# A change to a kernel

A Trainium2 kernel in raw Bass. Each change is traced through the code before it is run; then its result is given, and at the end why.

## The inputs

From the reference program:

~~~python
kernel_name = 'mk_recurrent_d2_jaxref_r8_ce2b8d'
~~~

The reference program's inputs, by name, type and shape:

~~~text
L0_attn_x: float32 [4, 1024, 256]
L0_attn_Wq: float32 [256, 256]
L0_attn_bq: float32 [256]
L0_attn_Bq: float32 [16, 256]
L0_attn_Aq: float32 [256, 16]
L0_attn_Wk: float32 [256, 256]
L0_attn_bk: float32 [256]
L0_attn_Bk: float32 [16, 256]
L0_attn_Ak: float32 [256, 16]
L0_attn_Wv: float32 [256, 256]
L0_attn_bv: float32 [256]
L0_attn_Bv: float32 [16, 256]
L0_attn_Av: float32 [256, 16]
L0_attn_Wo: float32 [256, 256]
L0_attn_bo: float32 [256]
L0_attn_Bo: float32 [16, 256]
L0_attn_Ao: float32 [256, 16]
L0_ffn_gate_w: float32 [32, 256]
L0_ffn_gate_bias: float32 [32]
L0_ffn_fc1_w: float32 [128, 256]
L0_ffn_fc2_w: float32 [256, 128]
L0_ffn_w1: float32 [32, 128, 128]
L0_ffn_w2: float32 [32, 128, 128]
L0_ffn_shared_up_w: float32 [512, 256]
L0_ffn_shared_down_w: float32 [256, 512]
L1_attn_Wq: float32 [2048, 256]
L1_attn_Wk: float32 [2048, 256]
L1_attn_Wv: float32 [2048, 256]
L1_attn_Wo: float32 [256, 2048]
L1_attn_bo: float32 [256]
L1_ffn_w1: float32 [704, 256]
L1_ffn_w2: float32 [704, 256]
L1_ffn_w3: float32 [256, 704]
~~~

## The kernel

This version passes the check below. Parts that the changes do not touch are left out, as marked.

~~~python
from contextlib import ExitStack
import numpy as np
import concourse.bass as bass
from concourse import mybir
F32 = mybir.dt.float32
FR = mybir.dt.float32r
BF16 = mybir.dt.bfloat16
ALU = mybir.AluOpType
ACT = mybir.ActivationFunctionType
AX = mybir.AxisListType
B, L, D = 4, 1024, 256
NTOK = B * L
CH = 512
NCH = NTOK // CH
E = 32
# ... lines 16 to 19 left out
NP, NQ = 16, 8
NTURN = B * NP
ACT_TURNS = (0, 1, 2, 3)
class Waits:
    def __init__(self, e):
        self.e, self.met = e, {}
    def wait_ge(self, sem, value):
        if value > self.met.get(id(sem), 0):
            self.e.wait_ge(sem, value)
            self.met[id(sem)] = value
class Psum:
    def __init__(self, nc, ctx):
        self.ps = ctx.enter_context(nc.psum_tensor("ps", [128, 8, 512], F32))
        self.full = [ctx.enter_context(nc.semaphore(f"bank{i}_full")) for i in range(8)]
        self.free = [ctx.enter_context(nc.semaphore(f"bank{i}_free")) for i in range(8)]
        self.fills, self.frees, self.at, self.need = [0] * 8, [0] * 8, {}, {}
        self.owner = [[(f, 0)] for f in self.free]
    def stage(self):
        self.at, self.need = {}, {}
        return self
    def take(self, step, *banks, fills=True, also=(), by=None):
        i = banks[0]
        self.fills[i] += fills
        self.frees[i] += by is None
        self.at[step] = (i, self.fills[i], self.frees[i])
        self.need[step] = list(dict.fromkeys(f for j in banks for f in self.owner[j]))
        for j in banks:
            self.owner[j] = [by or (self.free[i], self.frees[i]), *also]
    def ap(self, step):
        return self.ps[:, self.at[step][0], :]
    def pair(self, step):
        i = self.at[step][0]
        return self.ps[:, i:i + 2, :]
# ... lines 53 to 56 left out
    def filled(self, step):
        i, n, _ = self.at[step]
        return self.full[i], n
# ... lines 60 to 71 left out
def mm3(e, out, lh, ll, rh, rl, first, last):
    e.matmul(out, lh, rh, start=first, stop=False)
    e.matmul(out, lh, rl, start=False, stop=False)
    return e.matmul(out, ll, rh, start=False, stop=last)
def scope(nc, ctx, tag):
    def sem(name):
        return ctx.enter_context(nc.semaphore(f"{tag}_{name}"))
    def sb(name, shape, dt=F32):
# ... lines 80 to 86 stand in the diff
        for h in range(2 if m == 0 else 1):
            for a in range(2):
                for r in range(3):
                    rows = slice(64 * a + 16 * r, 64 * a + 16 * r + 16)
                    src = X["qk"][m, parts[r], g * 64:(g + 1) * 64, b * L:(b + 1) * L].rearrange(
                        "(p a d) t -> a d p t", p=2, a=2)[a]
                    if m:
                        e.dma_start(k[rows, :, :].bitcast(F32), src).then_inc(k_in, 16)
                    else:
                        e.dma_start(q[rows, h, :, :].bitcast(F32), src[:, :, h * CH:(h + 1) * CH]).then_inc(q_in[h], 16)
def load_values(e, X, b, c, v, v_in):
    r = b * L + c * 128
    e.dma_start(v.rearrange("p h d -> p (h d)"), X["v"][r:r + 128, :]).then_inc(v_in, 16)
def load_ones(e, one, k, ones_in):
# ... lines 101 to 115 stand in the diff
    w.wait_ge(*P.filled(s))
    w.wait_ge(M["nm_ready"], kh - 2)
    e.tensor_reduce(M["mx"][kh % 3][:, :, jt, h], P.pair(s), AX.X, ALU.max, negate=True).then_inc(P.free_sem(s), 1)
# ... lines 119 to 125 stand in the diff
                    ALU.min).then_inc(M["nm_ready"], 1)
def turn_rows(e, w, P, s, M):
    n = s[1]
    w.wait_ge(M["nm_ready"], n + 1)
    e.transpose(P.ap(s)[0:16, 0:128], M["nm"][n % 3][:, :], M["ident"][:, :]).then_inc(P.full_sem(s), 1)
def split_rows(e, w, P, s, M):
    n = s[1]
# ... lines 133 to 152 stand in the diff
    p += [("turn", 0, 0), ("turn", 0, 1), ("gate", 0), ("latent", 0), ("gate_turn", 0), ("groups", 0),
          ("w_shared",), ("w_experts", 0), ("shared", 0, 0), ("chosen", 0), ("shared", 0, 1), ("eight", 0),
          ("shared", 0, 2), ("weigh", 0), ("shared", 0, 3), ("qk", 0, 0), ("qk", 0, 1), ("qk_rest", 0, 0)]
    begun = {0: [("values", 0, 0)], 1: [("qk_rest", 0, 1), ("qk", 0, 2)], 2: [("values", 0, 1), ("w_experts", 1)],
             3: [("qk_rest", 0, 2), ("qk", 0, 3)], 5: [("qk_rest", 0, 3)], 10: [("w_experts", 2)],
             18: [("w_experts", 3)]}
    plan = {0: [("sums",)], 2: [("begin",)], 4: [("turn", 0)], 5: [("turn", 1)], 6: [("gate",)], 7: [("latent",)],
            8: [("gate_turn",)], 9: [("groups",)], 10: [("qk", 0)], 12: [("qk_rest", 0), ("chosen",)],
# ... lines 161 to 167 stand in the diff
            p.append(("load", c + 2))
        p += [("up", c, 0), ("up", c, 1)]
        for e in range(E):
            if c:
                p += [(s[0], c - 1, *s[1:]) for s in tail.get(e, [])]
                if c == NCH - 1 and e in (6, 16):
                    p.append(("ahead", e // 16))
            else:
                p += begun.get(e, [])
            if c + 1 < NCH:
# ... lines 178 to 196 stand in the diff
        sem, sb = scope(nc, ctx, "f")
        ident = M["ident"]
        xt = [M["xt"][:, i, :, :] for i in range(2)]
# ... lines 200 to 203 left out
        xh = [M["xh"][:, :, i * CH:(i + 1) * CH] for i in range(2)]
        xl = [M["xl"][:, :, i * CH:(i + 1) * CH] for i in range(2)]
# ... lines 206 to 228 left out
        r_s = hs[0][:, 0:2, :]
        r_1 = [hs[i][:, j:j + 2, :].rearrange("p a b -> p (a b)").rearrange("p (e o) -> p e o", e=8)
               for i, j in ((0, 2), (1, 0), (1, 2), (1, 0))]
# ... lines 232 to 257 stand in the diff
        w_in, b_in, s_in, e_in = sem("w_in"), sem("b_in"), sem("s_in"), sem("e_in")
        w1_in = [sem(f"w1_in{i}") for i in range(4)]
        aa_out = [sem(f"aa_out{i}") for i in range(2)]
        va_out = sem("va_out")
        half_set, ones_set, one_set = sem("half_set"), sem("ones_set"), sem("one_set")
        var_ready, rstd_ready, xn_ready, xh_ready = sem("var"), sem("rstd"), sem("xn"), sem("xh")
# ... lines 264 to 270 left out
        def sync(e):
            w = Waits(e)
            for s in plan:
                k, c = s[0], s[1] if len(s) > 1 else 0
                if k == "load":
                    if c >= 2:
                        w.wait_ge(*P.emptied(("turn", c - 2, 1)))
# ... lines 278 to 304 left out
                elif k == "qk_rest":
                    n, h, m = s[2] // 2, s[2] % 2, 4 * c + s[2]
                    w.wait_ge(*P.emptied(("qk", c, s[2])))
                    dst = X["qk"][n, :, h * 128:(h + 1) * 128, c * CH:(c + 1) * CH].rearrange("s p t -> p s t")
                    e.dma_start(dst, aa[m % 2][:, :, :].bitcast(F32)).then_inc(aa_out[m % 2], 16)
                elif k == "values":
                    w.wait_ge(*P.emptied(s))
                    dst = X["v"][c * CH + s[2] * 256:c * CH + (s[2] + 1) * 256, :].rearrange("(i p) f -> p i f", p=128)
                    e.dma_start(dst, va[:, :, :, :].rearrange("p i h d -> p i (h d)")).then_inc(va_out, 16)
                elif k == "ahead":
                    if c:
                        w.wait_ge(*P.filled(("up", NCH - 1, 15)))
                    else:
                        w.wait_ge(*P.filled(("values", NCH - 1, 1)))
                        w.wait_ge(*P.filled(("shared", NCH - 1, 3)))
                    for i in range(2):
                        w.wait_ge(aa_out[i], 16 * 2 * NCH)
                    w.wait_ge(va_out, 16 * 2 * NCH)
# ... lines 323 to 334 stand in the diff
            e.memset(M["one"][:, :].bitcast(F32), 1.0).then_inc(one_set, 1)
            for s in plan:
                k, c = s[0], s[1] if len(s) > 1 else 0
                if k == "sums":
                    w.wait_ge(half_set, 1)
                    w.wait_ge(var_ready, c + 1)
                    e.tensor_tensor(rstd[c % 2][:, :], var[c % 2][:, :], M["half"][:, 0:4],
                                    ALU.pow).then_inc(rstd_ready, 1)
        def scalar(e):
            w = Waits(e)
            def high(n, dst, src):
                e.activation(dst, src, ACT.Copy).then_inc(w_high, 1)
            for s in plan:
# ... lines 348 to 364 left out
                elif k == "turn":
# ... lines 366 to 368 left out
                    e.activation(xh[c % 2][:, s[2], :], P.ap(s), ACT.Copy).then_inc(xh_ready, 1)
                elif k == "gate":
                    w.wait_ge(*P.filled(s))
                    if c:
                        w.wait_ge(*P.emptied(("gate_turn", c - 1)))
                    e.activation(scT[:, :], P.ap(s)[0:E, :], ACT.Sigmoid).then_inc(P.free_sem(s), 1)
                elif k == "latent":
                    w.wait_ge(*P.filled(s))
                    if c >= 2:
                        w.wait_ge(*P.filled(("up", c - 2, E - 1)))
                    e.activation(lh[c % 2][:, :], P.ap(s), ACT.Copy).then_inc(xh_ready, 1)
                elif k == "qk":
# ... lines 381 to 383 left out
                    w.wait_ge(aa_out[m % 2], 16 * (m // 2))
                    e.activation(aa[m % 2][:, 0, :], P.ap(s), ACT.Identity,
                                 bias=M["bqk"][:, n, h:h + 1]).then_inc(aa_high, 1)
                elif k == "shared":
# ... lines 388 to 393 left out
                    if c >= 2:
                        w.wait_ge(*P.filled(("mix", c - 2, 1)))
                    e.activation(hs[c % 2][:, s[2], :], rl[u % 2][:, :], ACT.Square).then_inc(hs_ready, 1)
                elif k == "up":
# ... lines 398 to 402 left out
                    if d >= 4:
                        w.wait_ge(*P.filled(("down", (d - 4) // E, (d - 4) % E)))
# ... lines 405 to 407 left out
                elif k == "tail_turn":
                    w.wait_ge(*P.filled(s))
                    if c:
                        w.wait_ge(*P.filled(("mix", c - 1, 1)))
                    e.activation(yT[:, :], P.ap(s), ACT.Copy).then_inc(P.free_sem(s), 1)
                elif k == "mix":
                    w.wait_ge(*P.filled(s))
                    if c or s[2]:
                        w.wait_ge(*P.emptied(("mix", c, 0) if s[2] else ("mix", c - 1, 1)))
# ... lines 417 to 428 left out
        def tensor(e):
# ... lines 430 to 435 left out
            def mix_up(s, i):
# ... lines 437 to 443 left out
            for s in plan:
# ... lines 445 to 459 left out
                elif k == "gate":
                    w.wait_ge(*P.emptied(("turn", c, 0)))
                    w.wait_ge(*P.emptied(("turn", c, 1)))
                    w.wait_ge(w_low, LOW["gate"])
                    three(s, "wg", 0, 0, slice(0, 128), c)
                elif k == "gate_turn":
                    w.wait_ge(*P.emptied(("gate", c)))
# ... lines 467 to 469 left out
                elif k == "latent":
                    w.wait_ge(w_low, LOW["latent"])
                    three(s, "wf", 0, 0, slice(0, 128), c)
                elif k == "qk":
                    n, h = s[2] // 2, s[2] % 2
                    w.wait_ge(w_low, LOW["qk"[n]])
# ... lines 476 to 484 left out
                elif k == "shared":
                    w.wait_ge(w_low, LOW["shared"])
                    three(s, "ws", 0, 0, slice(s[2] * 128, (s[2] + 1) * 128), c)
                elif k == "up":
                    w.wait_ge(*P.emptied(("latent", c)))
# ... lines 490 to 501 left out
                elif k == "tail_turn":
                    w.wait_ge(*P.emptied(("down", c, E - 1)))
# ... lines 504 to 506 left out
                elif k == "mix" and c < NCH - 1:
                    w.wait_ge(hs_ready, 4 * (c + 1))
                    w.wait_ge(*P.emptied(("tail_turn", c)))
# ... lines 510 to 513 left out
                elif k == "mix_up":
                    mix = ("mix", c, s[2])
                    for ready in P.all_before(mix):
                        w.wait_ge(*ready)
                    w.wait_ge(hs_ready, 4 * (c + 1))
                    mix_up(mix, s[3])
                elif k == "mix_end":
                    mix = ("mix", c, s[2])
                    w.wait_ge(*P.emptied(("tail_turn", c)))
                    for i in range(2):
# ... lines 524 to 530 stand in the diff
            w = Waits(e)
            own = 0
            def mine(ins):
                nonlocal own
# ... lines 535 to 537 left out
            def low(dst, src, high, n):
                w.wait_ge(w_high, n)
                e.tensor_tensor(dst, src, high.bitcast(F32), ALU.subtract).then_inc(w_low, 1)
            e.memset(M["half"][:, :], -0.5).then_inc(half_set, 1)
            for s in plan:
                k, c = s[0], s[1] if len(s) > 1 else 0
                if k == "sums":
# ... lines 545 to 553 left out
                    e.tensor_scalar(var[i2][:, :], mv[i2][:, :, 1], EPS, None, ALU.add).then_inc(var_ready, 1)
# ... lines 555 to 569 left out
                elif k == "w_lora":
                    n, h = c, s[2]
                    dst = folded[n][:, h, :]
                    w.wait_ge(*P.filled(s))
                    e.scalar_tensor_tensor(out=dst, in0=P.ap(s)[:, 0:256], scalar=0.5, in1=dst, op0=ALU.mult,
                                           op1=ALU.add).then_inc(P.free_sem(s), 1)
                    if n == 0:
                        w.wait_ge(*P.emptied(s))
                        e.tensor_scalar(dst, dst, 0.25, None, ALU.mult).then_inc(w_scaled, 1)
# ... lines 579 to 596 left out
                elif k == "gate_turn":
                    w.wait_ge(*P.filled(s))
                    e.tensor_copy(sc[:, :, :], P.ap(s)[:, 0:4 * E].rearrange("p (i e) -> p i e",
                                                                            e=E)).then_inc(P.free_sem(s), 1)
# ... lines 601 to 616 left out
                elif k == "groups":
                    w.wait_ge(b_in, 96)
                    w.wait_ge(*P.emptied(("gate_turn", c)))
# ... lines 620 to 681 left out
                elif k == "down":
# ... lines 683 to 685 left out
                    if s[2] == 0 and c >= 2:
                        w.wait_ge(*P.filled(("tail_turn", c - 2)))
                    for i in range(4):
# ... lines 689 to 692 left out
                        else:
                            w.wait_ge(*(P.emptied(("down", c, s[2] - 1)) if i == 3 else (y_done, 3 * (d - 1) + i + 1)))
# ... lines 695 to 708 left out
        for s in plan:
            if s[0] in ("turn", "latent"):
                split[s] = len(split) + 1
        weights_of = {}
        M["half_done"] = [P.filled(("mix", NCH - 1, 1)), P.emptied(("mix", NCH - 1, 1))]
        block.sync(sync)
        block.gpsimd(pool)
        block.scalar(scalar)
        block.tensor(tensor)
        block.vector(vector)
# ... lines 719 to 745 stand in the diff
        p += ahead(2 * i + 1)
        if i + 1 < 16 * units:
            p.append(("score", i + 1, 0))
        if c:
            p.append(("pv", i - 1, 1))
        if side and (2 <= c <= 5 or c and i >= 16 * units - 8):
# ... lines 752 to 766 left out
def first_attention(nc, block, A, M, X):
    with ExitStack() as ctx:
        sem, sb = scope(nc, ctx, "a")
        ident = M["ident"]
        plan = first_attention_plan()
        P = M["banks"].stage()
        n_max = n_score = 0
        last = None
        for s in plan:
# ... lines 776 to 784 left out
            elif s[0] == "last":
                last = 0
# ... lines 787 to 793 left out
        pv_at = {s[1:]: i + 1 for i, s in enumerate(s for s in plan if s[0] == "pv")}
        qs, ks = M["qs"], M["ks"]
        va, vb = sb("v0", [128, 4, H0, 32]), sb("v1", [128, 8, H0, 32])
        vs = [M["v0"] + [va[:, c, :, :] for c in range(4)], [vb[:, c, :, :] for c in range(8)]]
        pt = [sb(f"pt{i}", [128, CH]) for i in range(12)]
        oT = [sb(f"oT{i}", [128, 4, L]) for i in range(2)]
        rc = [sb(f"rc{i}", [128, 16]) for i in range(2)]
        av = [sb(f"av{i}", [128, 256]) for i in range(2)]
# ... lines 802 to 829 stand in the diff
                    e.dma_start(raw[:, :, :], A[("f1T", "f2T")[n]].rearrange("(c p) o -> p c o",
                                                                               p=128)).then_inc(raw_in, 16)
                elif k == "load_v":
                    if n >= 2:
                        w.wait_ge(pv_done, pv_at[64 * (n - 1) - 1, 1])
# ... lines 835 to 844 stand in the diff
                w.wait_ge(*done)
            for x in M["fq"]:
                e.memset(x[:, :, FF:768].bitcast(F32), 0.0)
            e.memset(ones[:, :], 1.0).then_inc(gate_set, 1)
            e.memset(size[:, :], 0.0).then_inc(gate_set, 1)
            for s in plan:
                k, n = s[0], s[-1]
                if s[:2] == ("weights", "round"):
                    x, y = raw[:, :, :], M["fq"][n][:, :, 0:FF]
                    w.wait_ge(*P.emptied(("weights", "sum", n)))
# ... lines 855 to 862 left out
                    e.tensor_tensor(y, x, y.bitcast(F32), ALU.subtract).then_inc(rounded, 1)
                if k == "three":
                    gx = M["g"][:, n, :]
# ... lines 866 to 873 stand in the diff
                w.wait_ge(*done)
            for s in plan:
                k, n = s[0], s[-1]
                if k == "score":
# ... lines 878 to 888 left out
                elif k == "evac":
# ... lines 890 to 892 left out
                    if b >= 2:
                        w.wait_ge(*P.filled(("one", 8 * (b - 2) + 7)))
                    e.activation(oT[b % 2][:, g, h * CH:(h + 1) * CH], P.ap(("group", n)),
                                 ACT.Copy).then_inc(P.free_sem(("group", n)), 1)
        def tensor(e):
            w = Waits(e)
            for s in plan:
                k, n = s[0], s[-1]
                if s in P.at:
# ... lines 902 to 921 stand in the diff
                    c, group = i % 8, ("group", i // 8)
                    b, g = i // 64, i // 16 % 4
                    x = slice(256 * half, 256 * half + 256)
                    w.wait_ge(v_in[b % 2][c // 4], 64 * (b // 2 + 1))
                    if c == half == 0:
                        w.wait_ge(*P.before(group))
                    for j in range(4):
                        w.wait_ge(*P.emptied(("score", i, j // 2, j % 2)))
# ... lines 930 to 942 left out
                elif k == "two":
                    w.wait_ge(*P.emptied(("one", n)))
# ... lines 945 to 954 left out
        def vector(e):
            w = Waits(e)
            for s in plan:
# ... lines 958 to 964 left out
                elif s[:2] == ("weights", "sum"):
                    w.wait_ge(*P.filled(s))
                    e.tensor_scalar(thr[:, 0, n:n + 1], P.ap(s)[:, n:n + 1], 1.0 / (FF * D), 1e-8, ALU.mult,
                                    ALU.add).then_inc(P.free_sem(s), 1)
# ... lines 969 to 983 left out
                elif k == "three":
                    w.wait_ge(*P.filled(s))
                    w.wait_ge(s2_ready, n - 1)
                    e.tensor_tensor(s1[n % 2][:, :], P.ap(s)[:, 0:256], M["bob"][:, :],
                                    ALU.add).then_inc(P.free_sem(s), 1)
# ... lines 989 to 1016 left out
def gate_network(nc, A, M, X):
    with ExitStack() as ctx:
        sem, sb = scope(nc, ctx, "n")
        ident = M["ident"]
        plan = gate_network_plan()
        order = list(range(2, NCH)) + [0, 1]
        place = {c: i for i, c in enumerate(order)}
        P = M["banks"].stage()
# ... lines 1025 to 1041 left out
        one = sb("one", [128, 128])
# ... lines 1043 to 1049 left out
        xh = [M["xh"][:, :, i * CH:(i + 1) * CH] for i in range(2)]
        xl = [M["xl"][:, :, i * CH:(i + 1) * CH] for i in range(2)]
# ... lines 1052 to 1061 left out
        var_ready, rstd_ready, xn_ready, xh_ready = sem("var"), sem("rstd"), sem("xn"), sem("xh")
# ... lines 1063 to 1109 left out
                    e.tensor_tensor(rstd[i % 2][:, :], var[i % 2][:, :], M["half"][:, 0:4],
                                    ALU.pow).then_inc(rstd_ready, 1)
# ... lines 1112 to 1263 left out
def second_attention_plan():
    p, strides = [], []
    late = []
    def work(n):
# ... lines 1268 to 1282 left out
        if 2 * m < NTURN:
            for i in range(4):
                slot = 2 * i + 1 if n % NP or n == 0 else 4 + i
# ... lines 1286 to 1307 left out
    def stride(s, slots):
        out, turned = [("second", s - 1)] if s else [], []
        if s < len(strides):
            out.append(("first", s))
        if 1 <= s:
            if local(s - 1):
# ... lines 1314 to 1318 left out
                turned = thirds(s - 1)
            else:
                out += fourths(s - 2)
                if s >= 2 and not local(s - 2):
                    turned = thirds(s - 2)
# ... lines 1324 to 1341 left out
    for n in range(NTURN):
        b, at = n // NP, n % NP
        last = at == NP - 1
# ... lines 1345 to 1370 left out
    for at in (s - 2, s - 1, s):
# ... lines 1372 to 1378 left out
def second_attention(nc, A, M, X, out):
    with ExitStack() as ctx:
        sem, sb = scope(nc, ctx, "b")
        ps, ident = M["banks"].ps, M["ident"]
        plan, strides = second_attention_plan()
        P = M["banks"].stage()
# ... lines 1385 to 1395 left out
        nm_ready = sem("nm")
# ... lines 1397 to 1441 left out
        xh = [M["xh"], sb("xh1", [128, 2, L], FR)]
        xl = [M["xl"], sb("xl1", [128, 2, L], FR)]
# ... lines 1444 to 1447 left out
        qk = [qp, [x[:, 64:64 + L] for x in kp]]
# ... lines 1449 to 1456 left out
        nm = [sb(f"nm{i}", [128, 8]) for i in range(4)]
        sm = [sb(f"sm{i}", [128, 8]) for i in range(4)]
        rc = [sb(f"rc{i}", [128, 8]) for i in range(4)]
        gx = [sb(f"gx{i}", [128, 2, 256]) for i in range(2)]
# ... lines 1461 to 1472 left out
        s2_ready, fo_ready = sem("s2"), sem("fo")
# ... lines 1474 to 1482 left out
        def added_of(s):
            n, x, half = s
# ... lines 1485 to 1495 left out
        def sync(e):
# ... lines 1497 to 1501 left out
            for s in plan:
# ... lines 1503 to 1519 left out
                elif k == "earlier":
# ... lines 1521 to 1525 left out
                    x, at = vb_of(n) % 2, n % 2 * 128
# ... lines 1527 to 1607 left out
        def scalar(e):
            w = Waits(e)
            for s in plan:
# ... lines 1611 to 1643 left out
                elif k == "evac":
                    t, i = strides[n]
                    if not whole(t) or i % 4 == 3:
                        o, half = ("o", t, i // 4), i // 4
# ... lines 1648 to 1654 left out
        def tensor(e):
            w = Waits(e)
            for s in plan:
# ... lines 1658 to 1661 left out
                if k == "proj":
                    x, half, b = s[2], s[3], n // NP
# ... lines 1664 to 1679 left out
                elif k == "first":
                    t, i = strides[n]
                    q, kk = qp[t % 2], kp[t % 2]
                    half, at = i // 4, P.at[s][0]
                    w.wait_ge(set_up, 4)
                    for x in range(2):
                        w.wait_ge(added[x], 2 * t + half + 1)
# ... lines 1687 to 1701 left out
                elif k == "third":
# ... lines 1703 to 1714 left out
                    else:
# ... lines 1716 to 1718 left out
                        for c in range(3):
                            at = 384 * s[2] + 128 * c
                            m = e.transpose(P.ap(f)[:, c * 128:(c + 1) * 128], pp[n % 3][:, at:at + 128], ident[:, :])
                        m.then_inc(P.full_sem(f), 1)
                elif k == "fourth":
                    t, i = strides[n]
                    o, v, right = ("o", t, i // 4), vv[t // 2 % 2], t % 2 * 128
                    w.wait_ge(*P.emptied(("values", t // 2, NQ - 1)))
# ... lines 1727 to 1729 left out
                    if whole(t):
                        at = slice(i % 4 * 128, (i % 4 + 1) * 128)
# ... lines 1732 to 1756 left out
        def vector(e):
# ... lines 1758 to 1763 left out
            for s in plan:
                k, n = s[0], s[1]
                if k == "rope":
# ... lines 1767 to 1773 left out
                    e.tensor_tensor(qk[s[2]][n % 2][:, t], P.ap(f), cos[:, t], ALU.mult).then_inc(P.free_sem(f), 1)
                elif k == "first":
                    t, i = strides[n]
                    at = P.at[s][0]
# ... lines 1778 to 1818 left out
                elif k == "out":
# ... lines 1820 to 1822 left out
                    if g == 0:
                        w.wait_ge(fo_out[t % 2], 16 * (4 * b))
                        e.tensor_tensor(acc[:, t, :], p, bob[:, :], ALU.add).then_inc(P.free_sem(s), 1)
                        continue
                    w.wait_ge(*P.emptied(("out", n - 1, t)))
                    e.tensor_tensor(acc[:, t, :], p, acc[:, t, :], ALU.add).then_inc(P.free_sem(s), 1)
# ... lines 1829 to 1832 left out
            block.gpsimd(pool)
            block.scalar(scalar)
            block.tensor(tensor)
            block.vector(vector)
# ... lines 1837 to 1842 stand in the diff
        "g2": nc.dram_tensor("g2_rows", [NTOK, D], F32).ap(),
    }
    with ExitStack() as ctx:
        def sb(name, shape, dt=F32):
            return ctx.enter_context(nc.sbuf_tensor(name, shape, dt))
        M = {
            "banks": Psum(nc, ctx),
            "ident": sb("ident", [128, 128]),
# ... lines 1851 to 1859 stand in the diff
            "ones_in": ctx.enter_context(nc.semaphore("ones_in")),
            "nm_ready": ctx.enter_context(nc.semaphore("nm_ready")),
            "n2_high": ctx.enter_context(nc.semaphore("n2_high")),
            "stored": [ctx.enter_context(nc.semaphore(f"stored{i}")) for i in range(2)],
        }
        for n in ("c_in", "raw_in", "vraw_in", "w_high", "w_low", "v_high", "v_low"):
            M[n] = ctx.enter_context(nc.semaphore(n))
        w1b = [sb(f"w1b_{n}", [128, E // 2, 128], FR) for n in "hl"]
# ... lines 1868 to 1873 left out
        with ExitStack() as c0:
            M["g"] = c0.enter_context(nc.sbuf_tensor("g", [128, 32, 256], F32))
            M["wo"] = c0.enter_context(nc.sbuf_tensor("wo", [128, 2, 256], F32))
            M["bob"] = c0.enter_context(nc.sbuf_tensor("bob", [128, 256], F32))
            with ExitStack() as c2:
                for n in "hl":
                    M[f"w1_{n}"] = [c2.enter_context(nc.sbuf_tensor(f"w1_{n}", [128, E // 2, 128], FR))]
                M["one"] = c2.enter_context(nc.sbuf_tensor("one", [2, 128], FR))
# ... lines 1882 to 1892 stand in the diff
                    with ExitStack() as c1:
                        def sb1(name, shape, dt=F32):
                            return c1.enter_context(nc.sbuf_tensor(name, shape, dt))
                        for n in "hl":
                            M[f"wqkv_{n}"] = sb1(f"wqkv_{n}", [128, 2, 768], FR)
                            M[f"ws_{n}"] = sb1(f"ws_{n}", [128, 2, 512], FR)
                            M[f"wf_{n}"] = sb1(f"wf_{n}", [128, 2, 128], FR)
                            M[f"wg_{n}"] = sb1(f"wg_{n}", [128, 2, 128], FR)
# ... lines 1901 to 1912 left out
def layout(inputs):
# ... lines 1914 to 1940 left out
    ang = (np.arange(L, dtype=np.float32)[None, :] * inv[:, None]).astype(np.float32)
# ... lines 1942 to 1944 left out
    q, k = np.arange(128)[:, None], np.arange(128)[None, :]
    out["mask"] = np.ascontiguousarray(np.where(q >= k, 0.0, -3e38), dtype=np.float32)
    return out
# ... lines 1948 to 1954 stand in the diff
        A[name] = nc.dram_tensor(f"in_{name}", a.shape, mybir.dt.from_np(a.dtype), kind="ExternalInput").ap()
    out = nc.dram_tensor("out_0", (NTOK, D), F32, kind="ExternalOutput").ap()
    build(nc, A, out)
    r = run_bass_kernel_spmd(nc, [arrays], core_ids=[0])
    return r.results[0]["out_0"].reshape(B, L, D)
~~~

## The check

Each version is built for the chip and then run in the instruction-level simulator with its race detector on. The run must end, and the outputs must be finite and agree with the reference within bounds. A version can fail by a data race, a semaphore race, a deadlock, NaN or inf, wrong values, a read of memory that it has not written, or a refusal by the build. The simulator fills memory that was never written with NaN and refuses most reads of bytes that still belong to an earlier tile.

## Change 1, to the kernel above

~~~diff
--- before.py
+++ after.py
@@ -80,7 +80,12 @@
         return ctx.enter_context(nc.sbuf_tensor(f"{tag}_{name}", shape, dt))
     return sem, sb
 KS, KX = 48, 50
-BEGUN = 19
+BEGUN = 128
+AT_END = 6
+def max_buffer(u):
+    return int(u > 4 and u % 2 == 1)
+def max_loads(u):
+    return sum(max_buffer(v) == max_buffer(u) for v in range(u + 1))
 def load_unit(e, X, n, q, k, q_in, k_in):
     b, g = n // 4, n % 4
     for m, parts in ((1, (0, 0, 1)), (0, (0, 1, 0))):
@@ -101,15 +106,19 @@
     for a in range(2):
         dst = k[64 * a + KS:64 * a + KX, :, :].rearrange("r j (n t) -> r (j n) t", t=128)
         e.dma_start(dst.bitcast(F32), spread(one[:, :], 1, 16).bitcast(F32)).then_inc(ones_in, 16)
-def max_matmuls(e, w, P, s, M, qs, ks):
+def load_max(e, X, M, u):
+    i = max_buffer(u)
+    load_unit(e, X, u, M["qm"][i], M["km"][i], M["qm_in"][i], M["km_in"][i])
+def max_matmuls(e, w, P, s, M):
     n = s[1]
     u, half, j, t, h = n // 32, n // 16 % 2, n // 8 % 2, n // 2 % 4, n % 2
-    w.wait_ge(M["q_in"][u % 3][half], 96 * (u // 3 + 1))
-    w.wait_ge(M["k_in"][u % 3], 96 * (u // 3 + 1))
+    i = max_buffer(u)
+    w.wait_ge(M["qm_in"][i][half], 96 * max_loads(u))
+    w.wait_ge(M["km_in"][i], 96 * max_loads(u))
     for a in range(2):
         r = slice(64 * a, 64 * a + KS)
-        m = e.matmul(P.pair(s)[:, a, :], qs[u % 3][r, half, j, t * 128:(t + 1) * 128],
-                     ks[u % 3][r, j, h * CH:(h + 1) * CH], start=True, stop=True)
+        m = e.matmul(P.pair(s)[:, a, :], M["qm"][i][r, half, j, t * 128:(t + 1) * 128],
+                     M["km"][i][r, j, h * CH:(h + 1) * CH], start=True, stop=True)
     m.then_inc(P.full_sem(s), 1)
 def take_max(e, w, P, s, M):
     kh, jt, h = s[1] // 16, s[1] // 2 % 8, s[1] % 2
@@ -119,7 +128,7 @@
 def join_max(e, w, P, s, M):
     n = s[1]
     w.wait_ge(*P.emptied(("max", 16 * n + 15)))
-    if n >= 4:
+    if ("rows", n - 3) in P.at:
         w.wait_ge(*P.filled(("rows", n - 3)))
     m = M["mx"][n % 3]
     e.tensor_tensor(M["nm"][n % 3][:, :].rearrange("p (a j) -> p a j", a=2), m[:, :, :, 0], m[:, :, :, 1],
@@ -133,20 +142,38 @@
     p, rows = P.ap(s)[0:16, 0:128], M["n2"][n % 2]
     w.wait_ge(*P.filled(s))
     if n >= 2:
-        u = (n - 2) // 2
-        w.wait_ge(M["rows_in"][u % 3][n % 2], 64 * (u // 3 + 1))
+        w.wait_ge(M["rows_out"][n % 2], 16 * (n // 2))
     e.tensor_copy(rows[:, 0, :], p).then_inc(M["n2_high"], 1)
     w.wait_ge(M["n2_high"], n + 1)
     e.tensor_tensor(rows[:, 1, :], p, rows[:, 0, :].bitcast(F32), ALU.subtract).then_inc(P.free_sem(s), 1)
-def store_rows(e, w, P, s, M, qs):
+def store_rows(e, w, P, s, X, M):
     n = s[1]
-    i, h = n // 2 % 3, n % 2
     w.wait_ge(*P.emptied(s))
+    e.dma_start(X["nm"][n].rearrange("r p t -> p r t"), M["n2"][n % 2][:, :, :].bitcast(F32)).then_inc(M["rows_out"][n % 2], 16)
+def load_rows(e, w, X, M, n):
+    u, h = n // 2, n % 2
+    w.wait_ge(M["rows_out"][h], 16 * (u + 1))
     for a in range(2):
-        for r in range(2):
-            dst = qs[i][64 * a + KS + r:64 * a + KS + r + 1, h, :, :]
-            e.dma_start(dst.rearrange("a p (t q) -> a (p t) q", q=128).bitcast(F32),
-                        M["n2"][n % 2][8 * a:8 * a + 8, r, :].bitcast(F32)).then_inc(M["rows_in"][i][h], 16)
+        dst = M["qs"][u % 2][64 * a + KS:64 * a + KX, h, :, :].rearrange("r j t -> r (j t)")
+        e.dma_start(dst.bitcast(F32), X["nm"][n, :, 8 * a:8 * a + 8, :].rearrange(
+            "r p t -> r (p t)")).then_inc(M["rows_in"][u % 2][h], 16)
+def maxima_of_chunks():
+    at, x = {}, E
+    for u in range(BEGUN // 32):
+        at.setdefault(x, []).append(("load_max", u))
+        x += 8
+        for k in range(32):
+            n = 32 * u + k
+            if n >= BEGUN - AT_END:
+                break
+            y = x + k * 3 // 2
+            at.setdefault(y, []).append(("max", n))
+            if k % 16 == 15:
+                at[y].append(("both", n // 16))
+                at.setdefault(y + 3, []).append(("rows", n // 16))
+        x = y + 1
+    assert max(at) < E * NCH
+    return {(y // E, y % E): s for y, s in at.items()}
 def first_half_plan():
     p = [("load", 0), ("weights",), ("load", 1), ("sums", 0), ("begin", 0), ("w_first",)]
     p += [("w_lora", n, k) for n in range(4) for k in range(2)]
@@ -161,7 +188,7 @@
             13: [("qk", 1)], 15: [("qk_rest", 1), ("eight",)], 16: [("qk", 2)], 18: [("qk_rest", 2), ("weigh",)],
             19: [("qk", 3)], 20: [("values", 0)], 21: [("qk_rest", 3)], 22: [("shared", 0)], 24: [("shared", 1)],
             26: [("shared", 2)], 28: [("values", 1)], 30: [("shared", 3)]}
-    begin = range(7, E, 2)
+    begun_at = maxima_of_chunks()
     tail = {1: [("tail_turn",)], 3: [("mix", 0)], 5: [("mix", 1)]}
     for c in range(NCH):
         if c + 2 < NCH:
@@ -178,19 +205,17 @@
                 p += [(s[0], c + 1, *s[1:]) for s in plan.get(e, [])]
             if e + 2 < E:
                 p.append(("up", c, e + 2))
-            if c == NCH - 1 and e in begin:
-                p.append(("max", begin.index(e)))
+            p += begun_at.get((c, e), [])
             p.append(("down", c, e))
     last = NCH - 1
     def maximum(n):
-        x = len(begin) + n
-        return [("max", x), ("both", 0)] if x == 15 else [("max", x)]
+        x = BEGUN - AT_END + n
+        return [("max", x), ("both", x // 16)] if x % 16 == 15 else [("max", x)]
     p += [("mix_up", last, 0, 0)] + maximum(0)
     p += [("tail_turn", last)] + maximum(1)
     p += [("mix_up", last, 0, 1), ("mix_end", last, 0)] + maximum(2)
-    p += [("mix", last, 0), ("mix_up", last, 1, 0)] + maximum(3)
-    p += [("rows", 0)] + maximum(4)
-    p += [("mix_up", last, 1, 1)] + maximum(5)
+    p += [("mix", last, 0), ("mix_up", last, 1, 0)] + maximum(3) + maximum(4)
+    p += [("mix_up", last, 1, 1)] + maximum(5) + [("load_max", BEGUN // 32)]
     return p + [("mix_end", last, 1), ("mix", last, 1)]
 def first_half(nc, block, A, M, X):
     with ExitStack() as ctx:
@@ -232,26 +257,24 @@
         folded = r_qkv + [M["wo"]]
         plan = first_half_plan()
         P = M["banks"].stage()
-        small = n_max = 0
-        in_chunk = sum(s[0] == "max" for s in plan[:plan.index(("down", NCH - 1, E - 1))])
+        small, beside = 0, False
         for s in plan:
+            if s == ("load_max", 0):
+                beside = True
             if s[0] == "max":
-                x = 6 * (n_max % 2) if s[1] >= in_chunk else 0
+                x = 6 * (s[1] % 2) if s[1] >= BEGUN - AT_END else 0
                 P.take(s, x, x + 1)
-                n_max += 1
-            elif s[0] == "rows":
-                P.take(s, 4)
             elif s[0] == "mix_up":
                 if s[3] == 0:
                     P.take(("mix", *s[1:3]), 2 + s[2])
             elif s[0] in ("tail_turn", "mix") and s[1] == NCH - 1:
                 if s[0] == "tail_turn":
                     P.take(s, 5)
-            elif s[0] in ("w_lora", "turn", "gate", "gate_turn", "latent", "qk", "values", "shared", "tail_turn", "mix"):
-                P.take(s, small % 3)
+            elif s[0] in ("w_lora", "turn", "gate", "gate_turn", "latent", "qk", "values", "shared", "tail_turn", "mix", "rows"):
+                P.take(s, (2, 5)[small % 2] if beside else small % 3)
                 small += 1
             elif s[0] == "up":
-                P.take(s, 3 + (s[1] * E + s[2]) % 3)
+                P.take(s, 3 + (s[1] * E + s[2]) % (2 if beside else 3))
             elif s[0] == "down":
                 P.take(s, 6 + s[2] % 2)
         x_in = [sem(f"x_in{i}") for i in range(2)]
@@ -323,12 +346,21 @@
                     w.wait_ge(one_set, 1)
                     load_unit(e, X, c, M["qs"][c], M["ks"][c], M["q_in"][c], M["k_in"][c])
                     load_ones(e, M["one"], M["ks"][c], M["ones_in"])
+                    for h in range(2):
+                        load_rows(e, w, X, M, 2 * c + h)
                     if c == 1:
                         w.wait_ge(*P.filled(("turn", NCH - 1, 1)))
                         for i in range(4):
                             load_values(e, X, 0, i, M["v0"][i], M["v0_in"])
+                elif k == "load_max":
+                    if c:
+                        w.wait_ge(*P.filled(("max", 32 * c - 1)))
+                    else:
+                        for i in range(2):
+                            w.wait_ge(aa_out[i], 16 * 4)
+                    load_max(e, X, M, c)
                 elif k == "rows":
-                    store_rows(e, w, P, s, M, M["qs"])
+                    store_rows(e, w, P, s, X, M)
         def pool(e):
             w = Waits(e)
             e.memset(va[:, :, :, 16:32], 1.0).then_inc(ones_set, 1)
@@ -524,7 +556,7 @@
                         m = mix_end(mix, i)
                     m.then_inc(P.full_sem(mix), 1)
                 elif k == "max":
-                    max_matmuls(e, w, P, s, M, M["qs"], M["ks"])
+                    max_matmuls(e, w, P, s, M)
                 elif k == "rows":
                     turn_rows(e, w, P, s, M)
         def vector(e):
@@ -719,27 +751,35 @@
 GATE = [(s, m, 16 + 20 * m + at) for m in range(2) for s, at in (("load", 0), ("size", 6), ("sum", 8), ("round", 9))]
 def first_attention_plan():
     units = 4 * B
-    p = [("load_v", 0)]
-    late, emitted = [], BEGUN
+    p = [("load_v", 0), ("load_max", BEGUN // 32 + 1)]
+    late, emitted, loaded, turned = [(2, ("rows", BEGUN // 16 - 1))], BEGUN, 2, BEGUN // 16 - 1
     def ahead(slot):
-        nonlocal emitted
+        nonlocal emitted, turned
         out = []
         while late and late[0][0] <= slot:
             out.append(late.pop(0)[1])
-        n = min(slot + 24, BEGUN + 1 + slot * 10 // 8, 32 * units)
+            turned += 1
+            if turned <= 2 * loaded:
+                out.append(("load_rows", turned - 1))
+        n = min(BEGUN + max(0, slot - 6) * 4 // 5, 32 * units)
         while emitted < n:
             out.append(("max", emitted))
             emitted += 1
             if emitted % 16 == 0:
                 out.append(("both", emitted // 16 - 1))
-                late.append((slot + (2 if slot < 16 else 3), ("rows", emitted // 16 - 1)))
+                late.append((slot + 3, ("rows", emitted // 16 - 1)))
+            if emitted % 32 == 0 and emitted // 32 + 1 < units:
+                out.append(("load_max", emitted // 32 + 1))
         return out
     p += ahead(0) + [("score", 0, j) for j in range(2)]
     side = []
     for i in range(16 * units):
         u, h, c = i // 16, i // 8 % 2, i % 8
+        if (h, c) == (0, 1) and 1 <= u < units - 1:
+            p.append(("load", u + 1))
+            loaded = u + 2
+            p += [("load_rows", n) for n in range(2 * u + 2, min(turned, 2 * u + 4))]
         if (h, c) == (0, 1) and u + 2 < units:
-            p.append(("load", u + 2))
             if (u + 2) % 4 == 0:
                 p.append(("load_v", (u + 2) // 4))
         p += [("weights", s, m) for s, m, at in GATE if at == i]
@@ -802,28 +842,31 @@
         aT = [sb(f"aT{i}", [128, 2, 128]) for i in range(2)]
         s1 = [sb(f"s1{i}", [128, 256]) for i in range(2)]
         s2 = [sb(f"s2{i}", [128, 256]) for i in range(2)]
-        xb = [sb(f"xb{i}", [128, 256]) for i in range(3)]
+        xb = [sb(f"xb{i}", [128, 256]) for i in range(2)]
         raw, ones = sb("raw", [128, 2, FF]), sb("ones", [128, 128])
         size, thr = sb("size", [128, 3]), sb("thr", [128, 2, 3])
         q_in, k_in, rows_in, nm_ready = M["q_in"], M["k_in"], M["rows_in"], M["nm_ready"]
         v_in = [[M["v0_in"], sem("v0_in")], [sem(f"v1_in{i}") for i in range(2)]]
-        xb_in = [sem(f"xb_in{i}") for i in range(3)]
+        xb_in = [sem(f"xb_in{i}") for i in range(2)]
         raw_in, gate_set, size_ready, thr_ready, rounded = (
             sem("raw_in"), sem("gate_set"), sem("size"), sem("thr"), sem("rounded"))
-        ones_in = [M["ones_in"], M["ones_in"], sem("ones_in2")]
         pv_done, rc_ready, s2_ready, x1_ready = sem("pv"), sem("rc"), sem("s2"), sem("x1")
         def sync(e):
             w = Waits(e)
             for done in M["half_done"]:
                 w.wait_ge(*done)
-            load_ones(e, M["one"], ks[2], ones_in[2])
             for s in plan:
                 k, n = s[0], s[-1]
                 if k == "load":
-                    i = n % 3
-                    if n >= 3:
-                        w.wait_ge(*P.filled(("score", 16 * (n - 3) + 15, 1, 1)))
+                    i = n % 2
+                    w.wait_ge(*P.filled(("score", 16 * (n - 2) + 15, 1, 1)))
                     load_unit(e, X, n, qs[i], ks[i], q_in[i], k_in[i])
+                elif k == "load_rows":
+                    load_rows(e, w, X, M, n)
+                elif k == "load_max":
+                    if ("max", 32 * n - 33) in P.at:
+                        w.wait_ge(*P.filled(("max", 32 * n - 33)))
+                    load_max(e, X, M, n)
                 elif s[:2] == ("weights", "load"):
                     w.wait_ge(rounded, 3 * n)
                     w.wait_ge(gate_set, 2)
@@ -835,10 +878,10 @@
                     for c in range(0 if n else 4, 8):
                         load_values(e, X, n, c, vs[n % 2][c], v_in[n % 2][c // 4])
                 elif k == "rows":
-                    store_rows(e, w, P, s, M, qs)
+                    store_rows(e, w, P, s, X, M)
                 elif k == "one":
-                    w.wait_ge(x1_ready, n - 2)
-                    e.dma_start(xb[n % 3][:, :], A["x"][n * 128:(n + 1) * 128, :]).then_inc(xb_in[n % 3], 16)
+                    w.wait_ge(x1_ready, n - 1)
+                    e.dma_start(xb[n % 2][:, :], A["x"][n * 128:(n + 1) * 128, :]).then_inc(xb_in[n % 2], 16)
         def pool(e):
             w = Waits(e)
             for done in M["half_done"]:
@@ -866,8 +909,8 @@
                     w.wait_ge(*P.emptied(s))
                     e.tensor_tensor(s2[n % 2][:, :], s1[n % 2][:, :], gx, ALU.mult).then_inc(s2_ready, 1)
                     w.wait_ge(s2_ready, n + 1)
-                    w.wait_ge(xb_in[n % 3], 16 * (n // 3 + 1))
-                    e.tensor_tensor(gx, s2[n % 2][:, :], xb[n % 3][:, :], ALU.add).then_inc(x1_ready, 1)
+                    w.wait_ge(xb_in[n % 2], 16 * (n // 2 + 1))
+                    e.tensor_tensor(gx, s2[n % 2][:, :], xb[n % 2][:, :], ALU.add).then_inc(x1_ready, 1)
         def scalar(e):
             w = Waits(e)
             for done in M["half_done"]:
@@ -902,20 +945,21 @@
                     for ready in P.all_before(s):
                         w.wait_ge(*ready)
                 if k == "max":
-                    max_matmuls(e, w, P, s, M, qs, ks)
+                    max_matmuls(e, w, P, s, M)
                 elif k == "rows":
                     turn_rows(e, w, P, s, M)
                 elif k == "score":
                     i, j = s[1], s[2]
                     u, h, c = i // 16, i // 8 % 2, i % 8
-                    w.wait_ge(ones_in[u % 3], 32 if u % 3 == 2 else 64)
-                    w.wait_ge(rows_in[u % 3][h], 64 * (u // 3 + 1))
-                    w.wait_ge(k_in[u % 3], 96 * (u // 3 + 1))
+                    w.wait_ge(M["ones_in"], 64)
+                    w.wait_ge(rows_in[u % 2][h], 32 * (u // 2 + 1))
+                    w.wait_ge(q_in[u % 2][h], 96 * (u // 2 + 1))
+                    w.wait_ge(k_in[u % 2], 96 * (u // 2 + 1))
                     for a in range(2):
                         w.wait_ge(*P.before((*s, a)))
                     for a in range(2):
                         r = slice(64 * a, 64 * a + KX)
-                        e.matmul(P.ap((*s, a)), ks[u % 3][r, j, c * 128:(c + 1) * 128], qs[u % 3][r, h, j, :],
+                        e.matmul(P.ap((*s, a)), ks[u % 2][r, j, c * 128:(c + 1) * 128], qs[u % 2][r, h, j, :],
                                  start=True, stop=True).then_inc(P.full_sem((*s, a)), 1)
                 elif k == "pv":
                     i, half = s[1], s[2]
@@ -1837,6 +1881,7 @@
 def build(nc, A, out):
     X = {
         "qk": nc.dram_tensor("qk_parts", [2, 2, 256, NTOK], F32).ap(),
+        "nm": nc.dram_tensor("nm_rows", [32, 2, 16, 128], F32).ap(),
         "v": nc.dram_tensor("v_rows", [NTOK, H0 * 32], F32).ap(),
         "xT": nc.dram_tensor("xT_parts", [2, 2, 128, NTOK], F32).ap(),
         "x1": nc.dram_tensor("x1_rows", [NTOK, D], F32).ap(),
@@ -1851,9 +1896,12 @@
             "half": sb("half", [128, 8]),
             "xh": sb("xh", [128, 2, L], FR),
             "xl": sb("xl", [128, 2, L], FR),
-            "q_in": [[ctx.enter_context(nc.semaphore(f"q_in{i}{h}")) for h in range(2)] for i in range(3)],
-            "k_in": [ctx.enter_context(nc.semaphore(f"k_in{i}")) for i in range(3)],
-            "rows_in": [[ctx.enter_context(nc.semaphore(f"rows_in{i}{h}")) for h in range(2)] for i in range(3)],
+            "q_in": [[ctx.enter_context(nc.semaphore(f"q_in{i}{h}")) for h in range(2)] for i in range(2)],
+            "k_in": [ctx.enter_context(nc.semaphore(f"k_in{i}")) for i in range(2)],
+            "qm_in": [[ctx.enter_context(nc.semaphore(f"qm_in{i}{h}")) for h in range(2)] for i in range(2)],
+            "km_in": [ctx.enter_context(nc.semaphore(f"km_in{i}")) for i in range(2)],
+            "rows_in": [[ctx.enter_context(nc.semaphore(f"rows_in{i}{h}")) for h in range(2)] for i in range(2)],
+            "rows_out": [ctx.enter_context(nc.semaphore(f"rows_out{h}")) for h in range(2)],
             "rl": [sb(f"rl{i}", [128, CH]) for i in range(2)],
             "xt": sb("xt", [128, 2, 4, 256]),
             "v0_in": ctx.enter_context(nc.semaphore("v0_in")),
@@ -1882,11 +1930,13 @@
                 M["mx"] = [c2.enter_context(nc.sbuf_tensor(f"mx{i}", [128, 2, 8, 2], F32)) for i in range(3)]
                 M["nm"] = [c2.enter_context(nc.sbuf_tensor(f"nm{i}", [128, 16], F32)) for i in range(3)]
                 M["n2"] = [c2.enter_context(nc.sbuf_tensor(f"n2{i}", [16, 2, 128], FR)) for i in range(2)]
-                M["qs"] = [x.rearrange("p (h j a) b -> p h j (a b)", h=2, j=2) for x in
-                           (M["w1_h"][0][:, :, :], w1b[0][:, :, :])]
-                M["ks"] = [x.rearrange("p (j a) b -> p j (a b)", j=2) for x in (M["w1_l"][0][:, :, :], w1b[1][:, :, :])]
-                M["qs"].insert(0, M["xh"][:, :, :].rearrange("p h (j b) -> p h j b", j=2))
-                M["ks"].insert(0, M["xl"])
+                M["qs"] = [M["xh"][:, :, :].rearrange("p h (j b) -> p h j b", j=2),
+                           M["w1_h"][0][:, :, :].rearrange("p (h j a) b -> p h j (a b)", h=2, j=2)]
+                M["ks"] = [M["xl"], M["w1_l"][0][:, :, :].rearrange("p (j a) b -> p j (a b)", j=2)]
+                M["qm"] = [c2.enter_context(nc.sbuf_tensor("qm", [128, 2, 2, CH], FR)),
+                           w1b[0][:, :, :].rearrange("p (h j a) b -> p h j (a b)", h=2, j=2)]
+                M["km"] = [c2.enter_context(nc.sbuf_tensor("km", [128, 2, L], FR)),
+                           w1b[1][:, :, :].rearrange("p (j a) b -> p j (a b)", j=2)]
                 M["v0"] = [M["xt"][:, c // 2, c % 2 * 2:c % 2 * 2 + 2, :].rearrange("p a b -> p (a b)").rearrange(
                     "p (h d) -> p h d", h=H0) for c in range(4)]
                 with nc.Block() as block:
@@ -1948,7 +1998,7 @@
 def kernel(**inputs):
     from concourse import bacc
     from concourse.bass_utils import run_bass_kernel_spmd
-    nc = bacc.Bacc("TRN2", target_bir_lowering=False, num_devices=1)
+    nc = bacc.Bacc("TRN2", target_bir_lowering=False, num_devices=1, dynamic_dma_scratch_size=1024)
     arrays, A = {}, {}
     for name, a in layout(inputs).items():
         arrays[f"in_{name}"] = a
~~~

### Trace

1. Hunks in order:
- BEGUN 19→128, AT_END 6, `max_buffer`, `max_loads`.
- `load_max` and `max_matmuls` use qm/km.
- `join_max` guard becomes `("rows", n - 3) in P.at`.
- Row maxima go through DRAM `X["nm"]` (`store_rows`, `load_rows`, `rows_out`).
- `maxima_of_chunks` places maxima in chunks 1 to 7, with six at the end.
- Banks after `load_max 0`: small steps in 2 and 5, up in 3 and 4, max in 0 and 1.
- Sync gets `load_max` and `load_rows`.
- Attention plan is rebuilt. qs/ks go from three buffers to two, xb from three to two, and the row count is 32.
- New DRAM nm, new semaphores, new qm/km.
- `dynamic_dma_scratch_size=1024`.

2. Schedule. Unit 0 loads at x=32, its maxima run at y=40 to 86, and its rows land at 65 and 89. Unit 1 loads at 87 (maxima 95 to 141), unit 2 at 142 (150 to 196), unit 3 at 197. Unit 3 stops at n=121, k=25, y=205+37=242, below 256. Rows 6 lands at 230. The tail emits maxima 122 to 127 with `("both", 7)`; rows 7 is left to attention's `late`. All 128 are present exactly once.

3. Does `load_max 0` read qk before it is stored? It waits for `aa_out[i]` at 64. Each chunk makes two stores per buffer, so 64 covers chunks 0 and 1, which is batch 0 (1024 tokens). Chunk 1's last `qk_rest` is at c=0, e=21, before (1,0), so the wait is met and does not hang. Units 1 to 3 are batch 0 too. Unit 4 needs batch 1; it is loaded after `ahead`, which waits `16 * 2 * NCH` on both semaphores. Closed.

4. Reuse of qm/km. Units 0 to 4 and 6 use buffer 0, units 5 and 7 buffer 1. Loads 1 to 4 wait for `filled(("max", 32u-1))`. Load 5 writes w1b, whose last readers are the up matmuls. The sync engine passed `half_done` first, and the Trainium skill's tensor page has matmuls completing in program order. Load 6 waits for max 159, unit 4's last; load 7 for 191, unit 5's last. Counts: six DMAs per half give 96; `max_loads(5)=1`, `max_loads(6)=6`, `max_loads(7)=2`. Each new load follows a matmul that waited for the previous full count, so increments of two loads do not mix.

5. Which rows do the maxima read? `slice(64a, 64a+48)`, and three 16-row DMAs write exactly those. Rows 48 and 49 of qm are never read. No unwritten byte is met.

6. Does the n2 buffer recycle safely? `split_rows` n waits `rows_out[n%2]` at `16*(n//2)`, the store of n-2 landed; `store_rows` waits for `emptied(rows n)`. n=2 needs 16, n=31 needs 240. The load for n waits `16*(u+1)`, precisely store n. That respects the DMA page of the Trainium skill: a DMA reading another's output waits for the full completion.

7. Shapes. The store writes p r t from [16,2,128] into nm[n]. The load takes nm[n,:,8a:8a+8,:] as [2,1024], and the destination is two rows of [2,512] merged, also [2,1024]. Row 8a+jt maps to column jt*128, the same order as the old `(p t)`. Correct values.

8. `join_max` across the stages. both 8 overwrites nm[2], read by rows 5; rows 5 is not in the new P.at. Vector itself waited for `filled(rows 5)` in `split_rows`, so order holds. both 9 is covered by rows 6 likewise. both 10 finds rows 7 in P.at and waits.

9. PSUM transition. At (1,0) up(1,0) is in bank 5 and up(1,1) in bank 3. up(1,2) takes 3+34%2=3, and its need is up(1,1)'s release, performed by scalar before it in plan order. Small steps entering 5 need up(1,0). max 0 needs both owners of banks 0 and 1. In the tail, odd maxima take 6 and 7 after the down owners; mix takes 2 and 3, tail_turn 5. Ownership is recomputed by `take`; the tensor prologue lines that wait are left out for this stage.

10. `ahead` 0 at (7,6), step 230, loads rows 0 and 1; `ahead` 1 at (7,16) rows 2 and 3. All stores are earlier in the same queue. xh and xl are released by the existing values/shared waits, w1_h by up(7,15). ones_in reaches 2*2*16=64, and rows 48 and 49 of ks are not touched by later `load_unit` calls.

11. Attention rows. rows 7 comes at slot 2, turned=8. i=17: load 2 waits score 15, then load_rows 4 and 5. i=33: load 3 waits score 31, then rows 6 and 7. Afterwards a row is either loaded by `ahead` when `turned <= 2*loaded` or by the load branch; never twice. Rows 8: max count 144 at slot 26, rows at 29, picked up at i=49.

12. Are the last rows early enough for scores? The slot is 2i+1. Rows 30: 496 maxima at slot 466, rows near 469, while score 240 is emitted near 479. Rows 31: 512 maxima at slot 486, rows near 489 (i=244), and score 248 belongs to i=247. Load 15 is at i=225, slot 451, after score 223. No cycle. Score waits: q 96*(u//2+1), rows 32*(u//2+1); two DMAs per half give 32.

13. xb. DMA n overwrites xb of n-2 and waits x1_ready n-1, exactly three(n-2) done. A hang would need three(n-2) planned after one(n); the side-work lines are left out, but the aT, s1 and s2 pairs are two deep as well. `xb_in` at 16*(n//2+1) matches.

14. Space. qm adds 8192 B and km 4096 B, 12 KiB; the scratch goes from the 16 KiB carveout of the skill to a requested 1024, which would free 15 KiB. A total cannot be formed. Shown new DMAs are issued by sync, which uses no software ring. nm is 32 rows, indices 0 to 31. Semaphores grow by a handful.

15. Weighing. No fault follows from the printed lines. The riskiest new access is the DRAM round trip of the row maxima, closed by `w.wait_ge(M["rows_out"][h], 16 * (u + 1))`, with the two-deep qs reuse closed by the score wait. The remaining doubt is the space total and the hidden side-work order. The forecast is a pass.

Verdict before the run: it passes the check (chance of passing: 77 in 100).

### Result

The version passed the check. It also gave the right result on a Trainium2 chip.

## Why change 1 passed

A near version failed with a semaphore race:

~~~text
SemaphoreRace: DVE (I-19448) waits for semaphore $132 rows_out >= 208, which can be met by SP (I-10245) (incremented it to 208) and also by SP (I-10268) (incremented it to 224): on hardware the wait may pass after either.
~~~

From that version to this one:

~~~diff
--- before.py
+++ after.py
@@ -143,5 +143,5 @@
     w.wait_ge(*P.filled(s))
     if n >= 2:
-        w.wait_ge(M["rows_out"], 16 * (n - 1))
+        w.wait_ge(M["rows_out"][n % 2], 16 * (n // 2))
     e.tensor_copy(rows[:, 0, :], p).then_inc(M["n2_high"], 1)
     w.wait_ge(M["n2_high"], n + 1)
@@ -150,8 +150,8 @@
     n = s[1]
     w.wait_ge(*P.emptied(s))
-    e.dma_start(X["nm"][n].rearrange("r p t -> p r t"), M["n2"][n % 2][:, :, :].bitcast(F32)).then_inc(M["rows_out"], 16)
+    e.dma_start(X["nm"][n].rearrange("r p t -> p r t"), M["n2"][n % 2][:, :, :].bitcast(F32)).then_inc(M["rows_out"][n % 2], 16)
 def load_rows(e, w, X, M, n):
     u, h = n // 2, n % 2
-    w.wait_ge(M["rows_out"], 16 * (n + 1))
+    w.wait_ge(M["rows_out"][h], 16 * (u + 1))
     for a in range(2):
         dst = M["qs"][u % 2][64 * a + KS:64 * a + KX, h, :, :].rearrange("r j t -> r (j t)")
@@ -1902,5 +1902,5 @@
             "km_in": [ctx.enter_context(nc.semaphore(f"km_in{i}")) for i in range(2)],
             "rows_in": [[ctx.enter_context(nc.semaphore(f"rows_in{i}{h}")) for h in range(2)] for i in range(2)],
-            "rows_out": ctx.enter_context(nc.semaphore("rows_out")),
+            "rows_out": [ctx.enter_context(nc.semaphore(f"rows_out{h}")) for h in range(2)],
             "rl": [sb(f"rl{i}", [128, CH]) for i in range(2)],
             "xt": sb("xt", [128, 2, 4, 256]),
~~~

The easiest place to break was the DRAM round trip of the row maxima. `store_rows` lets SP issue a store once `P.emptied(s)` holds, with no wait for the preceding store. Stores n-1 and n-2 can therefore be in flight together.

The near version counted both on one semaphore and waited for `16 * (n - 1)`. The value 208 gives n = 14, which needs store 12. Each store adds 16 and SP issues them in order, so the SP increments to 208 and 224 are stores 12 and 13. The increments of store 13's early engines could fill the count, so 208 did not prove that store 12 had landed and `M["n2"][0]` could be rewritten.

Here `M["rows_out"][n % 2]` separates the parities. `split_rows` for n waits `16 * (n // 2)`, 112 for n = 14: stores 0, 2, ..., 12. Store 14 follows that split through `P.emptied`, so each semaphore has at most one store in flight and each value has one meaning. `load_rows` waits `16 * (u + 1)` on the same semaphore, exactly store n.

The deciding rule is in the message and in the Trainium skill's DMA page: two DMAs in flight together must not share a semaphore when a wait counts one of them and not the other.

The trace in hindsight. The forecast was right. Step 6 decided it, with the right counts, but never argued that only one store per parity is in flight.

Step 9 is false: "up(1,2) takes 3+34%2=3". `("up", c, e + 2)` is appended before `begun_at`, so `beside` is still false and the bank is 3 + 34 % 3 = 4. The first up under the new rule is up(1,3), also bank 4, which needs up(1,2) released.

Step 14 is false: "km 4096 B". [128, 2, 1024] at 4 bytes is 8192 B per partition, so qm and km add 16 KiB, not 12.

The pass settles the space total and the side-work order behind xb. Steps 9, 13 and 14 leaned on left-out lines.

To carry over. When a change sends alternating buffers through DMAs, check for each completion wait whether a later DMA on that semaphore can already be in flight before the DMAs that the wait counts have finished; with two buffers, one semaphore per buffer, and a buffer reuse that waits for its own last DMA, gives each value one meaning.
